# A change to a kernel

A Trainium2 kernel in raw Bass. Each change is traced through the code before it is run; then its result is given, and at the end why.

## The inputs

From the reference program:

~~~python
kernel_name = 'mk_prb_d1_jaxref_r8_63418c'
_drawn_inputs = setup_inputs
def setup_inputs(seed: int=0):
    np.random.seed(seed)
    _w = jnp.asarray
    def _L0_attn_setup():
        import jax, jax.numpy as jnp
        import numpy as np
        import math
        D_MODEL = 128
        NUM_HEADS = 16
        THETA = 10000.0
        def _rope(x, theta):
            n, d_k = (x.shape[-2], x.shape[-1])
            powers = jnp.arange(0, d_k, 2, dtype=jnp.float32) / d_k
            freqs = 1.0 / theta ** powers
            t = jnp.arange(n, dtype=jnp.float32)
            angles = jnp.outer(t, freqs)
            cos = jnp.cos(angles).astype(x.dtype)
            sin = jnp.sin(angles).astype(x.dtype)
            x_even = x[..., 0::2]
            x_odd = x[..., 1::2]
            rot_even = x_even * cos - x_odd * sin
            rot_odd = x_even * sin + x_odd * cos
            return jnp.stack([rot_even, rot_odd], axis=-1).reshape(x.shape)
        key = jax.random.key(seed)
        ks = jax.random.split(key, 5)
        B, N, D = (2, 256, D_MODEL)
        std = math.sqrt(2.0 / (D + D))
        x = jax.random.normal(ks[0], (B, N, D), dtype=jnp.float32)
        wq = jax.random.normal(ks[1], (D, D), dtype=jnp.float32) * std
        wk = jax.random.normal(ks[2], (D, D), dtype=jnp.float32) * std
        wv = jax.random.normal(ks[3], (D, D), dtype=jnp.float32) * std
        wo = jax.random.normal(ks[4], (D, D), dtype=jnp.float32) * std
        return {'x': x, 'wq': wq, 'wk': wk, 'wv': wv, 'wo': wo}
    _L0_attn_in = _L0_attn_setup()
    def _L0_ffn_setup():
        import jax, jax.numpy as jnp
        import numpy as np
        B, S, K, N = (8, 1024, 128, 128)
        key = jax.random.key(seed)
        k1, k2, k3, k4 = jax.random.split(key, 4)
        x = jax.random.normal(k1, (B, S, K), dtype=jnp.float32)
        CB = jnp.clip(jnp.round(jax.random.normal(k2, (N, K), dtype=jnp.float32) * 42.0), -127.0, 127.0)
        SCB = jax.random.uniform(k3, (N,), dtype=jnp.float32, minval=0.5, maxval=2.0)
        bias = jax.random.normal(k4, (N,), dtype=jnp.float32) * 0.02
        return {'x': x, 'CB': CB, 'SCB': SCB, 'bias': bias}
    _L0_ffn_in = _L0_ffn_setup()
    _d = {'L0_attn_x': _L0_attn_in['x'], 'L0_attn_wq': _L0_attn_in['wq'], 'L0_attn_wk': _L0_attn_in['wk'], 'L0_attn_wv': _L0_attn_in['wv'], 'L0_attn_wo': _L0_attn_in['wo'], 'L0_ffn_CB': _L0_ffn_in['CB'], 'L0_ffn_SCB': _L0_ffn_in['SCB'], 'L0_ffn_bias': _L0_ffn_in['bias']}
    _x0 = _d['L0_attn_x']
    _d['L0_attn_x'] = jax.random.normal(jax.random.fold_in(jax.random.key(seed), 1), (2, 1024, 128), dtype=_x0.dtype)
    del _x0
    return _d
def setup_inputs(seed=0):
    import zlib
    import numpy as np
    out = dict(_drawn_inputs(seed))
    spreads = {}
    factors = {'L0_attn_wq': 2.761, 'L0_attn_wk': 2.711, 'L0_ffn_bias': 8.0}
    for name, (base, spread) in spreads.items():
        noise = np.random.default_rng([zlib.crc32(name.encode()), seed]).standard_normal(out[name].shape)
        drawn = base * np.exp(spread * noise) if base else spread * noise
        out[name] = jnp.asarray(drawn.astype(out[name].dtype))
    for name, factor in factors.items():
        out[name] = (out[name] * factor).astype(out[name].dtype)
    return out
~~~

## The kernel

This version passes the check below. Parts that the changes do not touch are left out, as marked.

~~~python
from contextlib import ExitStack
import numpy as np
import concourse.bass as bass
from concourse import mybir
P = 128
BATCH, SEQ, DM = 2, 1024, 128
HEADS, DH = 16, 8
TILES = BATCH * SEQ // P
TPB = SEQ // P
HALF = 512
QUAD = 4
QUADS = BATCH * HEADS // QUAD
SLOTS = 3
PARTS = 3
GROUP = PARTS * DH
STACK = PARTS * GROUP
SHIFT = STACK
NSHIFT = 2
SCALE = float(1.0 / np.sqrt(np.float32(DH)))
EPS = 1e-5
LOWEST = -3.0e38
TWO_MINUS_ONES = float(np.frombuffer(np.array([0xBF80BF80], np.uint32).tobytes(), np.float32)[0])
F32 = mybir.dt.float32
BF16 = mybir.dt.bfloat16
ALU = mybir.AluOpType
ACT = mybir.ActivationFunctionType
FULL, D0, D1, D2 = range(4)
STEPS = [(D0, 0, 0), (D1, 0, None), (D2, 0, None)]
STEPS += [(FULL, 1, kb) for kb in range(4)]
STEPS += [(D0, 1, 4), (D1, 1, None), (D2, 1, None)]
NSTEPS = len(STEPS)
BANKS = [2 if kind == D2 else 4 for kind, _, _ in STEPS]
BANK_END = [sum(BANKS[:s + 1]) for s in range(NSTEPS)]
NBANKS = sum(BANKS)
MASKS = [{FULL: 0, D0: 1, D1: 2, D2: 1}[kind] for kind, _, _ in STEPS]
MASK_END = [sum(MASKS[:s + 1]) for s in range(NSTEPS)]
NMASKS = sum(MASKS)
LAST = {0: 2, 1: 9}
FIRST = {0: 0, 1: 3}
LAG = 2
B_RING = 3
STRIP = 32
P_RING = 5
UNITS = []
for t in range(TPB):
    together = {0: 4, 1: 4, 2: 2, 3: 2}.get(t, 1)
    UNITS += [(t, range(j, j + together)) for j in range(0, QUAD, together)]
NUNITS = len(UNITS)
HALF_UNITS = sum(t < TPB // 2 for t, _ in UNITS)
UNIT_BANK = [0, 1, 2, 5, 6, 9, 9, 10, 12, 14, 15, 17, 18, 20, 21, 23, 24, 25, 27, 28, 31, 31]
FIRST_UNIT_BANK = [-1] * 14 + [2, 3, 5, 7, 7, 9, 9, 9]
VALUE_BANK = [10, 13, 16, 20, 23, 26, 30, 33, 38, 42]
LAST_VALUE_BANK = [10, 12, 15, 20, 22, 25, 28, 33, 37, 39]
def unit_place(u, j):
    t, heads = UNITS[u]
    w = (t + 1) * P
    pitch = HALF if len(heads) == 2 else 256 if t == 1 else w
    return (j - heads[0]) * pitch, w
GROUPS = TILES // 2
EARLY = {10: 0, 14: 1, 18: 2, 22: 3, 26: 4, 29: 5}
TURN_BACK, PROJECT = 4, 6
TASKS = [("late", 4), ("late", 5), ("v", 0), ("v", 1), ("ffn", 0), ("ffn", 1), ("late", 6), ("late", 7)]
FIRST_TASKS = 3
TASK_AFTER = {0: (3, 0), 1: (3, 1), 3: (4, 0), 4: (4, 1), 5: (5, 0), 6: (5, 1), 8: (6, 0), 9: (6, 1), 11: (7, 0), 12: (7, 1)}
LATE = 4
def attention_ffn_kernel(nc, x, weights, rope, scb, bias, out):
    ctx = ExitStack()
    with ctx:
        def sb(name, shape, dt):
            return ctx.enter_context(nc.sbuf_tensor(name, shape, dt))
        def sem(name):
            return ctx.enter_context(nc.semaphore(name))
# ... lines 73 to 84 left out
        ident = sb("ident", [P, P], F32)
# ... lines 86 to 91 left out
        qs = sb("qs", [P, SLOTS, 2, QUAD, HALF], BF16)
        ks = sb("ks", [P, SLOTS, 2, QUAD, HALF], BF16)
        ring = sb("ring", [P, P_RING, QUAD * HALF], F32)
        mx = sb("mx", [P, 2, 16], F32)
        shifts = sb("shifts", [P, 2, 32], BF16)
        shiftsT = sb("shiftsT", [32, 2, P], BF16)
        ot = sb("ot", [P, QUADS, SEQ], F32)
        rden = sb("rden", [P, 2, 2 * HEADS], F32)
        on = sb("on", [P, 2, 2 * DM], F32)
# ... lines 101 to 103 left out
        def part(c, n):
            return parts[:, (c // 2) % 2, PARTS * (c % 2) + n, :]
        masked_scores = prod[:, :, :, :].rearrange("p u m q -> p u (m q)")
        y_sb = xn
        psA = ctx.enter_context(nc.psum_tensor("psA", [P, 4 * HALF], F32))
        psB = ctx.enter_context(nc.psum_tensor("psB", [P, B_RING * HALF], F32))
        psV = ctx.enter_context(nc.psum_tensor("psV", [P, HALF], F32))
        scratch = (nc.dram_tensor("q_scratch", [HEADS, PARTS + 2, DH, BATCH * SEQ], BF16),
                   nc.dram_tensor("k_scratch", [HEADS, PARTS, DH, BATCH * SEQ], BF16))
        def bank_a(n):
            return psA[:, n * HALF:(n + 1) * HALF]
        def bank_b(n):
            return psB[:, n * HALF:(n + 1) * HALF]
        def round_bank(r, w):
            if r % 2:
                return bank_a(w)
            return bank_b(w) if w < 3 else psV[:, :]
        def task_bank(n, m):
            return round_bank(0, 2 * (n % 2) + m)
        def turn_bank(g):
            return bank_a(g) if g < 2 else task_bank(1, g - 2)
        def raw(c, m):
            if c < LATE + 2:
                at = 8 * (c % 2) + 4 * m
                return xn[:, at:at + 4, :].rearrange("p t d -> p (t d)")
            at = (2 * (c % 2) + m) * HALF
            return xnT[:, at:at + HALF]
        ffn_sb = ot[:, 2:4, :]
        def result_bank(g, n):
            if g < GROUPS - 2:
                return bank_a(n)
            late = g - (GROUPS - 2)
            return bank_a(2 * late + n) if n < 2 else round_bank(0, 2 * late + n - 2)
# ... lines 137 to 161 left out
        task_filled = sem("task_filled")
        task_saved = sem("task_saved")
# ... lines 164 to 168 left out
        a_filled = sem("a_filled")
        a_drained = sem("a_drained")
        split_step = sem("split_step")
        shift_split = sem("shift_split")
        shift_turned = [sem(f"shift_turned{h}") for h in range(2)]
        shift_in = [sem(f"shift_in{h}") for h in range(2)]
        b_filled = sem("b_filled")
        exp_done = sem("exp_done")
# ... lines 177 to 187 left out
        y_out = sem("y_out")
        def wait(eng, semaphore, value):
            if value > 0:
                eng.wait_ge(semaphore, value)
        def stack_loaded(i):
            return 16 * (2 * PARTS * (i // SLOTS + 1) + i // SLOTS)
        ROUND_DMAS = 2 * PARTS + 2
        block = ctx.enter_context(nc.Block())
        @block.sync
        def _(sp):
            xv = x.rearrange("(t p) d -> p t d", p=P)
            for g in range(4):
                sp.dma_start(x_sb[:, 4 * g:4 * g + 4, :], xv[:, 4 * g:4 * g + 4, :]).then_inc(x_in[g], 16)
            for half in range(2):
                cols = slice(half * HALF, (half + 1) * HALF)
                sp.dma_start(rope_sb[:, :, cols], rope[:, :, cols]).then_inc(rope_in[half], 16)
            def store_part(c, n):
                tok = c // 2 * HALF
                sp.wait_ge((part1, part2, part3)[n], c + 1)
                for m in (n, PARTS + n) if c % 2 == 0 and n < 2 else (n,):
                    sp.dma_start(scratch[c % 2][:, m, :, tok:tok + HALF], part(c, n)).then_inc(scratch_out[c // 2], 16)
            def store_parts(r):
                for n in range(PARTS):
                    for c in (2 * r, 2 * r + 1):
                        store_part(c, n)
            def load_stack(i, hf):
                slot, heads, tok = i % SLOTS, slice((i % 4) * QUAD, (i % 4 + 1) * QUAD), (i // 4) * SEQ + hf * HALF
                ready = stack_in[slot][hf]
                for g in range(PARTS):
                    for source, first, stack in ((scratch[0], g, qs), (scratch[1], 0, ks)):
                        sp.dma_start(stack[g * GROUP:(g + 1) * GROUP, slot, hf, :, :],
                                     source[heads, first:first + PARTS, :, tok:tok + HALF]
                                     .rearrange("h p d t -> (p d) h t")).then_inc(ready, 16)
                if i >= SLOTS:
                    sp.dma_start(qs[SHIFT:SHIFT + NSHIFT, slot, hf, :, :],
                                 qs[SHIFT + NSHIFT:SHIFT + 2 * NSHIFT, slot, hf, :, :]).then_inc(ready, 16)
            def store_shifts(i, hf):
                slot = i % SLOTS
                sp.wait_ge(shift_turned[hf], 4 * (i + 1))
                sp.dma_start(qs[SHIFT:SHIFT + NSHIFT, slot, hf, :, :].rearrange("r h (t q) -> r (h t) q", q=P),
                             shiftsT[:, hf, :]).then_inc(shift_in[hf], 16)
            store_parts(0)
            sp.wait_ge(pads0_ready, 2)
            sp.wait_ge(scratch_out[0], 16 * ROUND_DMAS)
            load_stack(0, 0)
            store_parts(1)
            sp.wait_ge(scratch_out[1], 16 * ROUND_DMAS)
            load_stack(0, 1)
            sp.wait_ge(pads_ready, 4)
            load_stack(1, 0)
            load_stack(1, 1)
            store_shifts(0, 0)
            load_stack(2, 0)
            load_stack(2, 1)
            store_shifts(0, 1)
            for i in range(1, QUADS):
                store_shifts(i, 0)
                store_shifts(i, 1)
                if i in (1, 2):
                    store_parts(i + 1)
                if i + 2 < QUADS and i + 2 >= SLOTS:
                    if i == 2:
                        for r in range(2, 4):
                            sp.wait_ge(scratch_out[r], 16 * ROUND_DMAS)
                    sp.wait_ge(b_filled, i * NBANKS)
                    load_stack(i + 2, 0)
                    load_stack(i + 2, 1)
            ov = out.rearrange("(t p) d -> p t d", p=P)
            for g in range(GROUPS):
                sp.wait_ge(y_ready, g + 1)
                sp.dma_start(ov[:, 2 * g:2 * g + 2, :], y_sb[:, 2 * g:2 * g + 2, :]).then_inc(y_out, 16)
            sp.wait_ge(y_out, 16 * GROUPS)
        @block.gpsimd
        def _(pool):
            pool.memset(ident[:, :], 0.0).then_inc(ident_ready, 1)
            pool.wait_ge(ident_ready, 1)
            pool.affine_select(out=ident[:, :], in_=ident[:, :], compare_op=ALU.not_equal, fill=1.0, base=0,
                               pattern=[[-1, P]], channel_multiplier=1).then_inc(ident_ready, 1)
            pool.memset(exponent[:, :], -0.5).then_inc(rstd_step, 1)
            def pads(stack, slot, value, ready):
                pool.memset(stack[:, slot, :, :, :].rearrange("p a h t -> p (a h t)").bitcast(F32), value)\
                    .then_inc(ready, 1)
# ... lines 270 to 282 left out
            pads(ks, 1, TWO_MINUS_ONES, pads_ready)
            def third_part(c):
                pool.wait_ge(part2, c + 1)
                if c >= LATE:
                    pool.wait_ge(scratch_out[c // 2 - 2], 16 * ROUND_DMAS)
                left = rest[:, c % 2, :] if c < LATE else raw(c, 1)
                pool.tensor_tensor(part(c, 2), left, part(c, 1), ALU.subtract).then_inc(part3, 1)
            def rotate(c, m):
                n, cols = c - LATE, slice((c // 2 % 2) * HALF, (c // 2 % 2 + 1) * HALF)
                if m < 2:
                    pool.wait_ge(task_saved, TASKS.index(("late", c)) + 1)
                    pool.tensor_tensor(raw(c, m), raw(c, m), rope_sb[:, m, cols], ALU.mult).then_inc(late_step, 1)
                else:
                    pool.wait_ge(late_step, 2 * n + 2)
                    pool.tensor_tensor(raw(c, 0), raw(c, 0), raw(c, 1), ALU.add).then_inc(late_rotated, 1)
            def leave(c):
                pool.wait_ge(part1, c + 1)
                pool.tensor_tensor(raw(c, 1), raw(c, 0), part(c, 0), ALU.subtract).then_inc(late_rest, 1)
            third_part(0)
            third_part(1)
# ... lines 303 to 305 left out
            pads(ks, 2, TWO_MINUS_ONES, pads_ready)
            for half in range(2):
                pool.wait_ge(rope_in[half], 16)
            def copy_v(i, hf):
                tiles, ch = (i // 4) * TPB + hf * 4, (i % 4) * (QUAD * DH)
                src = v_all[:, tiles:tiles + 4, ch:ch + QUAD * DH].rearrange("p t (h d) -> p t h d", d=DH)
                pool.tensor_copy(va[:, hf * 4:hf * 4 + 4, :, 0:DH], src).then_inc(va_ready, 1)
            def mask(i, s):
                kind = STEPS[s][0]
                buf = ring[:, s % P_RING, :]
                pool.wait_ge(exp_done, i * NBANKS + BANK_END[s])
                if kind == D2:
                    views = [buf[:, 0:QUAD * 256].rearrange("p (h q) -> p h q", h=QUAD)[:, :, 0:P]]
                else:
                    blocks = buf.rearrange("p (h k q) -> p h k q", h=QUAD, k=4)
                    views = [blocks[:, :, k, :] for k in ((0,) if kind == D0 else (0, 3))]
                for view in views:
                    pool.affine_select(out=view, in_=view, compare_op=ALU.is_ge, fill=0.0, base=0,
                                       pattern=[[0, QUAD], [1, P]], channel_multiplier=-1).then_inc(masked, 1)
            def add_ffn(n):
                if n == 0:
                    pool.wait_ge(xn_ready, TILES)
                    pool.wait_ge(task_saved, TASKS.index(("ffn", 1)) + 1)
                tiles = slice(4 * n, 4 * n + 4)
                pool.tensor_tensor(x_sb[:, tiles, :].rearrange("p t d -> p (t d)"),
                                   x_sb[:, tiles, :].rearrange("p t d -> p (t d)"),
                                   ffn_sb[:, n // 2, (n % 2) * HALF:(n % 2 + 1) * HALF], ALU.add).then_inc(xb_ready, 1)
# ... lines 333 to 336 left out
            pool.wait_ge(cb_scaled, 2)
            pool.tensor_tensor(w_sb[:, 6, :], w_sb[:, 6, :], scb_sb[:, :], ALU.mult).then_inc(cb_scaled, 1)
            pool.memset(va[:, :, :, DH:DH + 1], 1.0).then_inc(cb_scaled, 1)
            rotate(4, 0)
            rotate(4, 1)
            rotate(4, 2)
            for i in range(QUADS):
                wait(pool, pv_done, i * NSTEPS - 3)
                if i == 0:
                    pool.wait_ge(task_saved, TASKS.index(("v", 1)) + 1)
                copy_v(i, 0)
                mask(i, 0)
                if i == 1:
                    third_part(4)
                if i == 2:
                    leave(7)
                mask(i, 1)
                if i == 1:
                    third_part(5)
                if i == 2:
                    third_part(6)
                wait(pool, pv_done, i * NSTEPS)
                copy_v(i, 1)
                mask(i, 2)
                if i == 2:
                    third_part(7)
                if i == 0:
                    rotate(5, 0)
                    rotate(5, 1)
                    rotate(5, 2)
                    leave(4)
                    rotate(6, 0)
                    rotate(6, 1)
                if i == 1:
                    rotate(7, 0)
                    rotate(7, 1)
                    rotate(7, 2)
                    leave(6)
                    add_ffn(0)
                    add_ffn(1)
                mask(i, 7)
                if i == 0:
                    leave(5)
                if i == 1:
                    add_ffn(2)
                mask(i, 8)
                if i == 0:
                    rotate(6, 2)
                if i == 1:
                    add_ffn(3)
                mask(i, 9)
        @block.scalar
        def _(act):
            act.dma_start(w_sb[:, 0:4, :], weights[:, 0:4, :]).then_inc(w_in, 16)
            act.wait_ge(x_in[3], 16)
            act.dma_start(w_sb[:, 4:7, :], weights[:, 4:7, :]).then_inc(w_late_in, 16)
            act.dma_start(scb_sb[:, :], scb.partition_broadcast(P)).then_inc(vec_in, 16)
            act.dma_start(bias_sb[:, :], bias.partition_broadcast(P)).then_inc(vec_in, 16)
            act.wait_ge(w_in, 16)
            act.activation(w_sb[:, 0:2, :], w_sb[:, 0:2, :], ACT.Copy, scale=SCALE).then_inc(wq_scaled, 1)
            def turned_rows(g):
                act.wait_ge(xn_turned, g + 1)
                act.activation(xnT[:, g * HALF:(g + 1) * HALF], turn_bank(g), ACT.Copy).then_inc(xnT_ready, 1)
            def parts_of(c, n):
                if c < LATE:
                    act.wait_ge((rotated, rest1)[n], c + 1)
                    source = (rot, rest)[n][:, c % 2, :]
                else:
                    act.wait_ge((late_rotated, late_rest)[n], c - LATE + 1)
                    act.wait_ge(scratch_out[c // 2 - 2], 16 * ROUND_DMAS)
                    source = raw(c, n)
                act.activation(part(c, n), source, ACT.Copy).then_inc((part1, part2)[n], 1)
            def save_task(n):
                kind, c = TASKS[n]
                act.wait_ge(task_filled, n + 1)
                for m in range(2):
                    if kind == "late":
                        dst = raw(c, m)
                    elif kind == "v":
                        dst = v_all[:, 8 * c + 4 * m:8 * c + 4 * m + 4, :].rearrange("p t d -> p (t d)")
                    else:
                        dst = ffn_sb[:, c, m * HALF:(m + 1) * HALF]
                    last = act.activation(dst, task_bank(n, m), ACT.Copy)
                last.then_inc(task_saved, 1)
            turned_rows(0)
            turned_rows(1)
# ... lines 423 to 426 left out
                if r == 0:
                    turned_rows(2)
                    turned_rows(3)
            for n in range(len(TASKS)):
                save_task(n)
            def exps(i, s, then=None):
                wait(act, pv_done, i * NSTEPS + s - P_RING + 1)
                for n in range(BANK_END[s] - BANKS[s], BANK_END[s]):
                    k = n - (BANK_END[s] - BANKS[s])
                    act.wait_ge(b_filled, i * NBANKS + n + 1)
                    act.activation(ring[:, s % P_RING, k * HALF:(k + 1) * HALF], bank_b(n % B_RING), ACT.Exp)\
                        .then_inc(exp_done, 1)
                    if then:
                        then(n)
            def save(i, hf):
                act.wait_ge(pv_done, i * NSTEPS + LAST[hf] + 1)
                act.activation(ot[:, i, hf * HALF:(hf + 1) * HALF], psV[:, :], ACT.Copy).then_inc(ot_saved, 1)
            PARTS_AFTER = {(0, 2): (4, 0), (0, 8): (5, 0), (0, 9): (4, 1), (1, 0): (5, 1), (1, 3): (6, 0), (1, 7): (7, 0),
                           (1, 9): (6, 1), (2, 3): (7, 1)}
            def body(i):
                for s in range(NSTEPS):
                    exps(i, s)
                    if (i, s) in PARTS_AFTER:
                        parts_of(*PARTS_AFTER[i, s])
                    if s == LAG - 1 and i > 0:
                        save(i - 1, 1)
                    if s == LAST[0] + LAG:
                        save(i, 0)
            def copy_turned(g):
                act.wait_ge(on_turned, g + 1)
                if g >= 2:
                    act.wait_ge(y_filled, g - 1)
                act.activation(onT[:, g % 2, :], result_bank(g, 2)[:, 0:2 * P], ACT.Copy).then_inc(onT_ready, 1)
            last = QUADS - 1
            for i in range(last):
                body(i)
            def beside(n):
                if n == VALUE_BANK[LAST[1]] - NBANKS + 1:
                    save(last - 1, 1)
                if n == LAST_VALUE_BANK[LAST[0]] + 1:
                    save(last, 0)
                if n - TURN_BACK in EARLY:
                    copy_turned(EARLY[n - TURN_BACK])
# ... lines 470 to 475 left out
        def _(dve):
            def statistics(g):
                dve.wait_ge(x_in[g], 16)
                for t in range(4 * g, 4 * g + 4):
                    last = dve.bn_stats(stats[:, t, :], x_sb[:, t, :])
                last.then_inc(ln_step, 1)
                dve.wait_ge(ln_step, 2 * g + 1)
                for t in range(4 * g, 4 * g + 4):
                    last = dve.bn_aggr(mv[:, t, :], stats[:, t, :])
                last.then_inc(ln_step, 1)
            def normalise(g):
                dve.wait_ge(rstd_ready, g + 1)
                for t in range(4 * g, 4 * g + 4):
                    dve.tensor_scalar(xn[:, t, :], x_sb[:, t, :], mv[:, t, 0:1], rstd[:, t:t + 1],
                                      ALU.subtract, ALU.mult).then_inc(xn_ready, 1)
# ... lines 491 to 500 left out
            def leave(c):
                dve.wait_ge(part1, c + 1)
                if c >= 2:
                    dve.wait_ge(part3, c - 1)
                dve.tensor_tensor(rest[:, c % 2, :], rot[:, c % 2, :], part(c, 0),
                                  ALU.subtract).then_inc(rest1, 1)
            for c in range(LATE):
                r, w = divmod(c, 2)
# ... lines 509 to 520 left out
            def maximum(i, u):
                t, heads = UNITS[u]
                dve.wait_ge(a_filled, i * NUNITS + u + 1)
                for j in heads:
                    at, w = unit_place(u, j)
                    col = j * 4 + t % 4
                    last = dve.tensor_tensor_reduce(masked_scores[:, u % 2, at:at + w],
                                                    psA[:, (u % 2) * SEQ + at:(u % 2) * SEQ + at + w],
                                                    cmask[:, SEQ - w:SEQ], 1.0, LOWEST, ALU.add, ALU.max,
                                                    mx[:, t // 4, col:col + 1])
                last.then_inc(a_drained, 1)
            def turn_shifts(i, hf):
                n = 2 * i + hf
                dve.wait_ge(a_drained, i * NUNITS + (NUNITS if hf else HALF_UNITS))
                dve.tensor_copy(shifts[:, hf, 0:16], mx[:, hf, :]).then_inc(split_step, 1)
                dve.wait_ge(split_step, n + 1)
                dve.tensor_tensor(shifts[:, hf, 16:32], mx[:, hf, :], shifts[:, hf, 0:16], ALU.subtract).then_inc(shift_split, 1)
                dve.wait_ge(shift_split, n + 1)
                wait(dve, shift_in[hf], 16 * i)
                for blk in range(4):
                    rows = slice(32 * blk, 32 * blk + 32)
                    dve.transpose(shiftsT[:, hf, rows], shifts[rows, hf, :]).then_inc(shift_turned[hf], 1)
            dve.wait_ge(cmask_ready, 2)
            for i in range(QUADS):
                for u in range(NUNITS):
                    maximum(i, u)
                    if u == HALF_UNITS - 1:
                        turn_shifts(i, 0)
                turn_shifts(i, 1)
            dve.wait_ge(part3, 8)
            def normalise_heads(g):
                dve.wait_ge(o_turned, g + 1)
                both = psA[:, 0:SEQ] if g < GROUPS - 1 else psA[:, SEQ:2 * SEQ]
                heads = both.rearrange("p (h c) -> p h c", c=32)
                if g >= 2:
                    dve.wait_ge(on_turned, g - 1)
                dve.reciprocal(rden[:, g % 2, :], heads[:, :, DH]).then_inc(recip_ready, 1)
                dve.wait_ge(recip_ready, g + 1)
                dve.tensor_tensor(on[:, g % 2, :].rearrange("p (h d) -> p h d", d=DH), heads[:, :, 0:DH],
                                  rden[:, g % 2, :].unsqueeze(2).to_broadcast([P, 2 * HEADS, DH]),
                                  ALU.mult).then_inc(on_ready, 1)
            def result(g):
                dve.wait_ge(y_filled, g + 1)
                dve.tensor_tensor(y_sb[:, 2 * g:2 * g + 2, :].rearrange("p t d -> p (t d)"),
                                  result_bank(g, 3)[:, 0:2 * P],
                                  x_sb[:, 2 * g:2 * g + 2, :].rearrange("p t d -> p (t d)"),
                                  ALU.add).then_inc(y_ready, 1)
# ... lines 568 to 582 left out
        def _(pe):
            pe.wait_ge(ident_ready, 2)
            def turn_rows(g):
                for t in range(4 * g, 4 * g + 4):
                    pe.wait_ge(xn_ready, t + 1)
                    mm = pe.transpose(turn_bank(g)[:, (t % 4) * P:(t % 4 + 1) * P], xn[:, t, :], ident[:, :])
                mm.then_inc(xn_turned, 1)
            def project_round(r):
                pe.wait_ge(xnT_ready, r + 1)
                for w in range(4):
                    mm = pe.matmul(round_bank(r, w), w_sb[:, w, :], xnT[:, r * HALF:(r + 1) * HALF],
                                   start=True, stop=True)
                    if w % 2:
                        mm.then_inc(projected, 1)
            turn_rows(0)
            turn_rows(1)
# ... lines 599 to 604 left out
            def task(n, m):
                kind, c = TASKS[n]
                if m == 0:
                    pe.wait_ge(xnT_ready, 4 if n else 3)
                    if n >= 2:
                        pe.wait_ge(task_saved, n - 1)
                    if kind == "v":
                        pe.wait_ge(w_late_in, 16)
                    if kind == "ffn":
                        pe.wait_ge(cb_scaled, 4)
                if kind == "late":
                    mm = pe.matmul(task_bank(n, m), w_sb[:, 2 * (c % 2) + m, :],
                                   xnT[:, (c // 2) * HALF:(c // 2 + 1) * HALF], start=True, stop=True)
                else:
                    for t in range(4):
                        at = (TPB * c + 4 * m + t) * P
                        mm = pe.matmul(task_bank(n, m)[:, t * P:(t + 1) * P], xnT[:, at:at + P],
                                       w_sb[:, 4 if kind == "v" else 6, :], start=True, stop=True)
                if m == 1:
                    mm.then_inc(task_filled, 1)
            def stack(tensor, i, j, start, size):
                half, at = divmod(start, HALF)
                return tensor[:, i % SLOTS, half, j, at:at + size]
            def score_tile(psum, at, size, keys, queries):
                for strip in range(0, P, STRIP):
                    mm = pe.matmul(psum[strip:strip + STRIP, at:at + size], keys[:, strip:strip + STRIP], queries,
                                   start=True, stop=True)
                return mm
            def scores(i, u):
                t, heads = UNITS[u]
                if u in (0, HALF_UNITS):
                    pe.wait_ge(stack_in[i % SLOTS][u // HALF_UNITS], stack_loaded(i))
                wait(pe, a_drained, i * NUNITS + u - 1)
                for j in heads:
                    at, w = unit_place(u, j)
                    for k in range(0, w, HALF):
                        size = min(HALF, w - k)
                        mm = score_tile(psA, (u % 2) * SEQ + at + k, size, stack(qs, i, j, t * P, P), stack(ks, i, j, k, size))
                mm.then_inc(a_filled, 1)
            def shifted(i, s, k):
                kind, hf, kb = STEPS[s]
                n = BANK_END[s] - BANKS[s] + k
                wait(pe, exp_done, i * NBANKS + n - B_RING + 1)
                if k == 0 and s == FIRST[hf]:
                    pe.wait_ge(shift_in[hf], (i + 1) * 16)
                if kind in (FULL, D0):
                    pieces = [(0, k, kb, 0)]
                elif kind == D1:
                    pieces = [(0, k, 4 * hf + 1, P), (3 * P, k, 4 * hf + 3, 3 * P)]
                else:
                    pieces = [(0, 2 * k, 4 * hf + 2, 2 * P), (2 * P, 2 * k + 1, 4 * hf + 2, 2 * P)]
                for col, j, b, q0 in pieces:
                    size = HALF - q0
                    mm = score_tile(bank_b(n % B_RING), col, size, stack(ks, i, j, b * P, P), stack(qs, i, j, hf * HALF + q0, size))
                mm.then_inc(b_filled, 1)
            def values(i, s):
                kind, hf, kb = STEPS[s]
                if kind == FULL:
                    pe.wait_ge(exp_done, i * NBANKS + BANK_END[s])
                else:
                    pe.wait_ge(masked, i * NMASKS + MASK_END[s])
                if s == FIRST[hf]:
                    wait(pe, ot_saved, 2 * i + hf)
                if s == 0 or s == 7:
                    pe.wait_ge(va_ready, 2 * i + (s == 7) + 1)
                if kind in (FULL, D0):
                    pieces = [(kb, 0, HALF, 0)]
                elif kind == D1:
                    pieces = [(4 * hf + 1, P, HALF, 0), (4 * hf + 3, 3 * P, HALF, 3 * P)]
                else:
                    pieces = [(4 * hf + 2, 2 * P, 256, 0)]
                for b, q0, pitch, at in pieces:
                    for j in range(QUAD):
                        src = ring[:, s % P_RING, j * pitch + at:j * pitch + at + HALF - q0]
                        mm = pe.matmul(psV[32 * j:32 * j + 32, q0:HALF], va[:, b, j, :], src,
                                       start=(s == FIRST[hf]), stop=(s == LAST[hf]))
                mm.then_inc(pv_done, 1)
            def body(i, then=None):
                last = i == QUADS - 1
                for s in range(NSTEPS):
                    for k in range(BANKS[s]):
                        n = BANK_END[s] - BANKS[s] + k
                        shifted(i, s, k)
                        for u in range(NUNITS):
                            if i == 0 and FIRST_UNIT_BANK[u] == n:
                                scores(0, u)
                            if i > 0 and UNIT_BANK[u] == NBANKS + n:
                                scores(i, u)
                        for u in range(NUNITS):
                            if not last and max(UNIT_BANK[u], 0 if i else FIRST_UNIT_BANK[-1]) == n:
                                scores(i + 1, u)
                        for v in range(NSTEPS):
                            if (LAST_VALUE_BANK if last else VALUE_BANK)[v] == n:
                                values(i, v)
                            elif VALUE_BANK[v] == NBANKS + n and i > 0:
                                values(i - 1, v)
                        if then:
                            then(n)
            for n in range(FIRST_TASKS):
                for m in range(2):
                    task(n, m)
            pe.wait_ge(products, 8)
            for u in range(FIRST_UNIT_BANK.count(-1)):
                scores(0, u)
                if u in TASK_AFTER:
                    task(*TASK_AFTER[u])
            pe.wait_ge(task_saved, len(TASKS))
            for i in range(QUADS - 1):
                body(i)
            def turn(g, m, quads=range(4)):
                b, q = divmod(2 * g, TPB)
                if m == 0 and 0 in quads:
                    if g == 0:
                        pe.wait_ge(a_drained, QUADS * NUNITS)
                    elif g < GROUPS - 1:
                        pe.wait_ge(on_ready, g)
# ... lines 721 to 729 left out
                if m == 1 and 3 in quads:
                    mm.then_inc(o_turned, 1)
            def turn_back(g):
                pe.wait_ge(on_ready, g + 1)
                if 0 < g < GROUPS - 2:
                    pe.wait_ge(onT_ready, g)
                for m in range(2):
                    mm = pe.transpose(result_bank(g, 2)[:, m * P:(m + 1) * P], on[:, g % 2, m * P:(m + 1) * P],
                                      ident[:, :])
                mm.then_inc(on_turned, 1)
            def project(g):
                pe.wait_ge(onT_ready, g + 1)
                if 0 < g < GROUPS - 2:
                    pe.wait_ge(y_ready, g)
                for m in range(2):
                    mm = pe.matmul(result_bank(g, 3)[:, m * P:(m + 1) * P], onT[:, g % 2, m * P:(m + 1) * P],
                                   w_sb[:, 5, :], start=True, stop=True)
                mm.then_inc(y_filled, 1)
            def early(n):
                if n - PROJECT in EARLY:
                    project(EARLY[n - PROJECT])
                if n - TURN_BACK in EARLY:
                    turn_back(EARLY[n - TURN_BACK])
                for m in range(2):
                    if n - m in EARLY:
                        turn(EARLY[n - m], m)
                    if n == NBANKS - 2 + m:
                        turn(GROUPS - 2, m, range(3))
# ... lines 758 to 781 left out
def kernel(L0_attn_x, L0_attn_wq, L0_attn_wk, L0_attn_wv, L0_attn_wo, L0_ffn_CB, L0_ffn_SCB, L0_ffn_bias):
# ... lines 783 to 796 left out
    args = [nc.dram_tensor(n, a.shape, mybir.dt.from_np(a.dtype), kind="ExternalInput").ap() for n, a in arrays.items()]
    y = nc.dram_tensor("y", (BATCH * SEQ, DM), F32, kind="ExternalOutput").ap()
# ... lines 799 to 802 left out
~~~

## The check

Each version is built for the chip and then run in the instruction-level simulator with its race detector on. The run must end, and the outputs must be finite and agree with the reference within bounds. A version can fail by a data race, a semaphore race, a deadlock, NaN or inf, wrong values, a read of memory that it has not written, or a refusal by the build. The simulator fills memory that was never written with NaN and refuses most reads of bytes that still belong to an earlier tile.

## Change 1, to the kernel above

~~~diff
--- before.py
+++ after.py
@@ -47,10 +47,14 @@
     UNITS += [(t, range(j, j + together)) for j in range(0, QUAD, together)]
 NUNITS = len(UNITS)
 HALF_UNITS = sum(t < TPB // 2 for t, _ in UNITS)
-UNIT_BANK = [0, 1, 2, 5, 6, 9, 9, 10, 12, 14, 15, 17, 18, 20, 21, 23, 24, 25, 27, 28, 31, 31]
-FIRST_UNIT_BANK = [-1] * 14 + [2, 3, 5, 7, 7, 9, 9, 9]
-VALUE_BANK = [10, 13, 16, 20, 23, 26, 30, 33, 38, 42]
+UNIT_BANK = [-5, -3, -1, 0, 3, 4, 5, 9, 10, 10, 11, 13, 13, 16, 18, 20, 20, 22, 23, 24, 27, 28]
+MAXIMA_BANK = [13, 33]
+VALUE_BANK = [10, 13, 16, 20, 23, 27, 31, 36, 40, 43]
 LAST_VALUE_BANK = [10, 12, 15, 20, 22, 25, 28, 33, 37, 39]
+def unit_bank(i, u):
+    return max(NBANKS * (i - 1) + UNIT_BANK[u], -1) if i else -1
+def ring_place(i, n):
+    return NBANKS * i + n + sum(NBANKS * b + m < NBANKS * i + n for b in range(QUADS - 1) for m in MAXIMA_BANK)
 def unit_place(u, j):
     t, heads = UNITS[u]
     w = (t + 1) * P
@@ -59,9 +63,11 @@
 GROUPS = TILES // 2
 EARLY = {10: 0, 14: 1, 18: 2, 22: 3, 26: 4, 29: 5}
 TURN_BACK, PROJECT = 4, 6
-TASKS = [("late", 4), ("late", 5), ("v", 0), ("v", 1), ("ffn", 0), ("ffn", 1), ("late", 6), ("late", 7)]
+TASKS = [("late", 4), ("late", 5), ("v", 0), ("v", 1), ("ffn", 0), ("ffn", 1), ("late", 6), ("max", 0), ("late", 7),
+         ("max", 1)]
 FIRST_TASKS = 3
-TASK_AFTER = {0: (3, 0), 1: (3, 1), 3: (4, 0), 4: (4, 1), 5: (5, 0), 6: (5, 1), 8: (6, 0), 9: (6, 1), 11: (7, 0), 12: (7, 1)}
+TASK_AFTER = {0: (3, 0), 1: (3, 1), 3: (4, 0), 4: (4, 1), 5: (5, 0), 6: (5, 1), 8: (6, 0), 9: (6, 1), 11: (7, 0), 12: (8, 0),
+              13: (8, 1)}
 LATE = 4
 def attention_ffn_kernel(nc, x, weights, rope, scb, bias, out):
     ctx = ExitStack()
@@ -93,8 +99,8 @@
         ks = sb("ks", [P, SLOTS, 2, QUAD, HALF], BF16)
         ring = sb("ring", [P, P_RING, QUAD * HALF], F32)
         mx = sb("mx", [P, 2, 16], F32)
-        shifts = sb("shifts", [P, 2, 32], BF16)
-        shiftsT = sb("shiftsT", [32, 2, P], BF16)
+        maxT = sb("maxT", [16, 2, P], F32)
+        shiftsT = sb("shiftsT", [16, 2, 2, P], BF16)
         ot = sb("ot", [P, QUADS, SEQ], F32)
         rden = sb("rden", [P, 2, 2 * HEADS], F32)
         on = sb("on", [P, 2, 2 * DM], F32)
@@ -170,7 +176,7 @@
         a_drained = sem("a_drained")
         split_step = sem("split_step")
         shift_split = sem("shift_split")
-        shift_turned = [sem(f"shift_turned{h}") for h in range(2)]
+        max_saved = sem("max_saved")
         shift_in = [sem(f"shift_in{h}") for h in range(2)]
         b_filled = sem("b_filled")
         exp_done = sem("exp_done")
@@ -191,6 +197,7 @@
                 eng.wait_ge(semaphore, value)
         def stack_loaded(i):
             return 16 * (2 * PARTS * (i // SLOTS + 1) + i // SLOTS)
+        SHIFT_DMAS = 2
         ROUND_DMAS = 2 * PARTS + 2
         block = ctx.enter_context(nc.Block())
         @block.sync
@@ -223,9 +230,10 @@
                                  qs[SHIFT + NSHIFT:SHIFT + 2 * NSHIFT, slot, hf, :, :]).then_inc(ready, 16)
             def store_shifts(i, hf):
                 slot = i % SLOTS
-                sp.wait_ge(shift_turned[hf], 4 * (i + 1))
-                sp.dma_start(qs[SHIFT:SHIFT + NSHIFT, slot, hf, :, :].rearrange("r h (t q) -> r (h t) q", q=P),
-                             shiftsT[:, hf, :]).then_inc(shift_in[hf], 16)
+                sp.wait_ge(shift_split, 2 * i + hf + 1)
+                for r in range(NSHIFT):
+                    sp.dma_start(qs[SHIFT + r:SHIFT + r + 1, slot, hf, :, :].rearrange("r h (t q) -> r (h t) q", q=P),
+                                 shiftsT[:, hf, r, :]).then_inc(shift_in[hf], 16)
             store_parts(0)
             sp.wait_ge(pads0_ready, 2)
             sp.wait_ge(scratch_out[0], 16 * ROUND_DMAS)
@@ -239,17 +247,18 @@
             store_shifts(0, 0)
             load_stack(2, 0)
             load_stack(2, 1)
+            store_parts(2)
             store_shifts(0, 1)
             for i in range(1, QUADS):
                 store_shifts(i, 0)
+                if i == 1:
+                    store_parts(3)
                 store_shifts(i, 1)
-                if i in (1, 2):
-                    store_parts(i + 1)
-                if i + 2 < QUADS and i + 2 >= SLOTS:
+                if i + 2 < QUADS:
                     if i == 2:
                         for r in range(2, 4):
                             sp.wait_ge(scratch_out[r], 16 * ROUND_DMAS)
-                    sp.wait_ge(b_filled, i * NBANKS)
+                    sp.wait_ge(b_filled, ring_place(i, 0))
                     load_stack(i + 2, 0)
                     load_stack(i + 2, 1)
             ov = out.rearrange("(t p) d -> p t d", p=P)
@@ -306,6 +315,14 @@
             pads(ks, 2, TWO_MINUS_ONES, pads_ready)
             for half in range(2):
                 pool.wait_ge(rope_in[half], 16)
+            def split_maxima(i, hf):
+                n = 2 * i + hf
+                high, low = shiftsT[:, hf, 0, :], shiftsT[:, hf, 1, :]
+                pool.wait_ge(max_saved, n + 1)
+                wait(pool, shift_in[hf], i * (16 * SHIFT_DMAS))
+                pool.tensor_copy(high, maxT[:, hf, :]).then_inc(split_step, 1)
+                pool.wait_ge(split_step, n + 1)
+                pool.tensor_tensor(low, maxT[:, hf, :], high, ALU.subtract).then_inc(shift_split, 1)
             def copy_v(i, hf):
                 tiles, ch = (i // 4) * TPB + hf * 4, (i % 4) * (QUAD * DH)
                 src = v_all[:, tiles:tiles + 4, ch:ch + QUAD * DH].rearrange("p t (h d) -> p t h d", d=DH)
@@ -313,7 +330,7 @@
             def mask(i, s):
                 kind = STEPS[s][0]
                 buf = ring[:, s % P_RING, :]
-                pool.wait_ge(exp_done, i * NBANKS + BANK_END[s])
+                pool.wait_ge(exp_done, ring_place(i, BANK_END[s] - 1) + 1)
                 if kind == D2:
                     views = [buf[:, 0:QUAD * 256].rearrange("p (h q) -> p h q", h=QUAD)[:, :, 0:P]]
                 else:
@@ -337,53 +354,43 @@
             pool.wait_ge(cb_scaled, 2)
             pool.tensor_tensor(w_sb[:, 6, :], w_sb[:, 6, :], scb_sb[:, :], ALU.mult).then_inc(cb_scaled, 1)
             pool.memset(va[:, :, :, DH:DH + 1], 1.0).then_inc(cb_scaled, 1)
-            rotate(4, 0)
-            rotate(4, 1)
-            rotate(4, 2)
+            def rotate_all(c):
+                for m in range(3):
+                    rotate(c, m)
+            rotate_all(4)
+            rotate_all(5)
+            split_maxima(0, 0)
+            leave(4)
+            leave(5)
+            third_part(4)
+            third_part(5)
+            rotate_all(6)
+            rotate_all(7)
+            split_maxima(0, 1)
             for i in range(QUADS):
                 wait(pool, pv_done, i * NSTEPS - 3)
                 if i == 0:
                     pool.wait_ge(task_saved, TASKS.index(("v", 1)) + 1)
                 copy_v(i, 0)
                 mask(i, 0)
-                if i == 1:
-                    third_part(4)
-                if i == 2:
-                    leave(7)
                 mask(i, 1)
-                if i == 1:
-                    third_part(5)
-                if i == 2:
-                    third_part(6)
                 wait(pool, pv_done, i * NSTEPS)
                 copy_v(i, 1)
                 mask(i, 2)
-                if i == 2:
+                if i + 1 < QUADS:
+                    split_maxima(i + 1, 0)
+                if i == 0:
+                    leave(6)
+                    leave(7)
+                    third_part(6)
                     third_part(7)
-                if i == 0:
-                    rotate(5, 0)
-                    rotate(5, 1)
-                    rotate(5, 2)
-                    leave(4)
-                    rotate(6, 0)
-                    rotate(6, 1)
                 if i == 1:
-                    rotate(7, 0)
-                    rotate(7, 1)
-                    rotate(7, 2)
-                    leave(6)
-                    add_ffn(0)
-                    add_ffn(1)
+                    for n in range(4):
+                        add_ffn(n)
                 mask(i, 7)
-                if i == 0:
-                    leave(5)
-                if i == 1:
-                    add_ffn(2)
                 mask(i, 8)
-                if i == 0:
-                    rotate(6, 2)
-                if i == 1:
-                    add_ffn(3)
+                if i + 1 < QUADS:
+                    split_maxima(i + 1, 1)
                 mask(i, 9)
         @block.scalar
         def _(act):
@@ -409,6 +416,11 @@
             def save_task(n):
                 kind, c = TASKS[n]
                 act.wait_ge(task_filled, n + 1)
+                if kind == "max":
+                    act.activation(maxT[:, c, :], task_bank(n, 0)[0:16, 0:P], ACT.Copy).then_inc(max_saved, 1)
+                    act.wait_ge(max_saved, c + 1)
+                    act.sem_inc(task_saved, 1)
+                    return
                 for m in range(2):
                     if kind == "late":
                         dst = raw(c, m)
@@ -427,25 +439,39 @@
                 if r == 0:
                     turned_rows(2)
                     turned_rows(3)
-            for n in range(len(TASKS)):
+            for n in range(len(TASKS) - 1):
                 save_task(n)
+            for n in range(2):
+                parts_of(4, n)
+                parts_of(5, n)
+            save_task(len(TASKS) - 1)
+            def save_maxima(i, hf):
+                e = ring_place(i - 1, MAXIMA_BANK[hf]) + 1
+                act.wait_ge(b_filled, e + 1)
+                act.wait_ge(shift_split, 2 * i + hf - 1)
+                act.activation(maxT[:, hf, :], bank_b(e % B_RING)[0:16, 0:P], ACT.Copy).then_inc(max_saved, 1)
+                act.wait_ge(max_saved, 2 * i + hf + 1)
+                act.sem_inc(exp_done, 1)
             def exps(i, s, then=None):
                 wait(act, pv_done, i * NSTEPS + s - P_RING + 1)
                 for n in range(BANK_END[s] - BANKS[s], BANK_END[s]):
                     k = n - (BANK_END[s] - BANKS[s])
-                    act.wait_ge(b_filled, i * NBANKS + n + 1)
-                    act.activation(ring[:, s % P_RING, k * HALF:(k + 1) * HALF], bank_b(n % B_RING), ACT.Exp)\
+                    e = ring_place(i, n)
+                    act.wait_ge(b_filled, e + 1)
+                    act.activation(ring[:, s % P_RING, k * HALF:(k + 1) * HALF], bank_b(e % B_RING), ACT.Exp)\
                         .then_inc(exp_done, 1)
                     if then:
                         then(n)
             def save(i, hf):
                 act.wait_ge(pv_done, i * NSTEPS + LAST[hf] + 1)
                 act.activation(ot[:, i, hf * HALF:(hf + 1) * HALF], psV[:, :], ACT.Copy).then_inc(ot_saved, 1)
-            PARTS_AFTER = {(0, 2): (4, 0), (0, 8): (5, 0), (0, 9): (4, 1), (1, 0): (5, 1), (1, 3): (6, 0), (1, 7): (7, 0),
-                           (1, 9): (6, 1), (2, 3): (7, 1)}
+            PARTS_AFTER = {(0, 2): (6, 0), (0, 3): (7, 0), (0, 5): (6, 1), (0, 6): (7, 1)}
             def body(i):
+                def turned(n):
+                    if n in MAXIMA_BANK:
+                        save_maxima(i + 1, MAXIMA_BANK.index(n))
                 for s in range(NSTEPS):
-                    exps(i, s)
+                    exps(i, s, then=turned)
                     if (i, s) in PARTS_AFTER:
                         parts_of(*PARTS_AFTER[i, s])
                     if s == LAG - 1 and i > 0:
@@ -529,24 +555,10 @@
                                                     cmask[:, SEQ - w:SEQ], 1.0, LOWEST, ALU.add, ALU.max,
                                                     mx[:, t // 4, col:col + 1])
                 last.then_inc(a_drained, 1)
-            def turn_shifts(i, hf):
-                n = 2 * i + hf
-                dve.wait_ge(a_drained, i * NUNITS + (NUNITS if hf else HALF_UNITS))
-                dve.tensor_copy(shifts[:, hf, 0:16], mx[:, hf, :]).then_inc(split_step, 1)
-                dve.wait_ge(split_step, n + 1)
-                dve.tensor_tensor(shifts[:, hf, 16:32], mx[:, hf, :], shifts[:, hf, 0:16], ALU.subtract).then_inc(shift_split, 1)
-                dve.wait_ge(shift_split, n + 1)
-                wait(dve, shift_in[hf], 16 * i)
-                for blk in range(4):
-                    rows = slice(32 * blk, 32 * blk + 32)
-                    dve.transpose(shiftsT[:, hf, rows], shifts[rows, hf, :]).then_inc(shift_turned[hf], 1)
             dve.wait_ge(cmask_ready, 2)
             for i in range(QUADS):
                 for u in range(NUNITS):
                     maximum(i, u)
-                    if u == HALF_UNITS - 1:
-                        turn_shifts(i, 0)
-                turn_shifts(i, 1)
             dve.wait_ge(part3, 8)
             def normalise_heads(g):
                 dve.wait_ge(o_turned, g + 1)
@@ -612,6 +624,9 @@
                         pe.wait_ge(w_late_in, 16)
                     if kind == "ffn":
                         pe.wait_ge(cb_scaled, 4)
+                if kind == "max":
+                    turn_maxima(0, c, task_bank(n, 0)).then_inc(task_filled, 1)
+                    return
                 if kind == "late":
                     mm = pe.matmul(task_bank(n, m), w_sb[:, 2 * (c % 2) + m, :],
                                    xnT[:, (c // 2) * HALF:(c // 2 + 1) * HALF], start=True, stop=True)
@@ -641,12 +656,21 @@
                         size = min(HALF, w - k)
                         mm = score_tile(psA, (u % 2) * SEQ + at + k, size, stack(qs, i, j, t * P, P), stack(ks, i, j, k, size))
                 mm.then_inc(a_filled, 1)
+            def turn_maxima(i, hf, to):
+                pe.wait_ge(a_drained, i * NUNITS + (NUNITS if hf else HALF_UNITS))
+                return pe.matmul(to[0:16, 0:P], mx[:, hf, :], ident[:, :], start=True, stop=True)
+            def turn_in_ring(i, hf):
+                e = ring_place(i - 1, MAXIMA_BANK[hf]) + 1
+                wait(pe, exp_done, e - B_RING + 1)
+                turn_maxima(i, hf, bank_b(e % B_RING)).then_inc(b_filled, 1)
             def shifted(i, s, k):
                 kind, hf, kb = STEPS[s]
                 n = BANK_END[s] - BANKS[s] + k
-                wait(pe, exp_done, i * NBANKS + n - B_RING + 1)
+                e = ring_place(i, n)
+                out_bank = bank_b(e % B_RING)
+                wait(pe, exp_done, e - B_RING + 1)
                 if k == 0 and s == FIRST[hf]:
-                    pe.wait_ge(shift_in[hf], (i + 1) * 16)
+                    pe.wait_ge(shift_in[hf], (i + 1) * (16 * SHIFT_DMAS))
                 if kind in (FULL, D0):
                     pieces = [(0, k, kb, 0)]
                 elif kind == D1:
@@ -655,12 +679,12 @@
                     pieces = [(0, 2 * k, 4 * hf + 2, 2 * P), (2 * P, 2 * k + 1, 4 * hf + 2, 2 * P)]
                 for col, j, b, q0 in pieces:
                     size = HALF - q0
-                    mm = score_tile(bank_b(n % B_RING), col, size, stack(ks, i, j, b * P, P), stack(qs, i, j, hf * HALF + q0, size))
+                    mm = score_tile(out_bank, col, size, stack(ks, i, j, b * P, P), stack(qs, i, j, hf * HALF + q0, size))
                 mm.then_inc(b_filled, 1)
             def values(i, s):
                 kind, hf, kb = STEPS[s]
                 if kind == FULL:
-                    pe.wait_ge(exp_done, i * NBANKS + BANK_END[s])
+                    pe.wait_ge(exp_done, ring_place(i, BANK_END[s] - 1) + 1)
                 else:
                     pe.wait_ge(masked, i * NMASKS + MASK_END[s])
                 if s == FIRST[hf]:
@@ -685,14 +709,12 @@
                     for k in range(BANKS[s]):
                         n = BANK_END[s] - BANKS[s] + k
                         shifted(i, s, k)
-                        for u in range(NUNITS):
-                            if i == 0 and FIRST_UNIT_BANK[u] == n:
-                                scores(0, u)
-                            if i > 0 and UNIT_BANK[u] == NBANKS + n:
-                                scores(i, u)
-                        for u in range(NUNITS):
-                            if not last and max(UNIT_BANK[u], 0 if i else FIRST_UNIT_BANK[-1]) == n:
-                                scores(i + 1, u)
+                        for ahead in (i + 1, i + 2):
+                            for u in range(NUNITS):
+                                if ahead < QUADS and unit_bank(ahead, u) == i * NBANKS + n:
+                                    scores(ahead, u)
+                        if n in MAXIMA_BANK and not last:
+                            turn_in_ring(i + 1, MAXIMA_BANK.index(n))
                         for v in range(NSTEPS):
                             if (LAST_VALUE_BANK if last else VALUE_BANK)[v] == n:
                                 values(i, v)
@@ -704,10 +726,13 @@
                 for m in range(2):
                     task(n, m)
             pe.wait_ge(products, 8)
-            for u in range(FIRST_UNIT_BANK.count(-1)):
-                scores(0, u)
-                if u in TASK_AFTER:
-                    task(*TASK_AFTER[u])
+            for i in range(2):
+                for u in range(NUNITS):
+                    if unit_bank(i, u) < 0:
+                        scores(i, u)
+                        if i == 0 and u in TASK_AFTER:
+                            task(*TASK_AFTER[u])
+            task(len(TASKS) - 1, 0)
             pe.wait_ge(task_saved, len(TASKS))
             for i in range(QUADS - 1):
                 body(i)
~~~

### Trace

1. The diff, hunk by hunk.
 - Constants: new `UNIT_BANK`, `MAXIMA_BANK`, `VALUE_BANK`, `unit_bank` and `ring_place`; `FIRST_UNIT_BANK` goes.
 - `TASKS` gains two "max" entries (ten tasks); `TASK_AFTER` is renumbered.
 - Buffers: `maxT` is new, `shiftsT` becomes [16,2,2,128], `shifts` goes. Semaphore `shift_turned` is replaced by `max_saved`.
 - SP: two shift DMAs per half (`SHIFT_DMAS`), `store_parts` earlier, `b_filled` threshold by `ring_place`.
 - Pool: `split_maxima`, with rotations and parts moved earlier.
 - ACT: max branch in `save_task`, `save_maxima`, new `PARTS_AFTER`, exps by `ring_place`.
 - DVE: `turn_shifts` goes.
 - PE: `turn_maxima`, `turn_in_ring`, ring indices, score schedule, preamble.

2. Ring numbering. `BANK_END` is 4,8,10,14,18,22,26,30,34,36, so `NBANKS` is 36. `ring_place(0,13)` = 13, the turn takes 14, `ring_place(0,14)` = 15; `ring_place(0,33)` = 34, the turn 35, `ring_place(0,34)` = 36; `ring_place(1,0)` = 38. Body 7 has no turns, and `range(QUADS - 1)` agrees. PE issues the turn right after `shifted` at n=13 or 33; ACT's `then=turned` saves it right after that exp. Both use `ring_place(...)+1`, so every `b_filled` position is consumed in order.

3. Can PE overwrite a maxima bank before ACT reads it? The next user of that bank waits `exp_done` at e-2, and the slot's count comes from `act.sem_inc(exp_done, 1)`. A bare sequencer increment is no completion signal, the Trainium skill warns in its PSUM page. Here `act.wait_ge(max_saved, 2 * i + hf + 1)` stands before it, and the copy itself raises `max_saved`. ACT is strict FIFO, so earlier exps have finished too; the increment cannot overtake them. The same pattern serves `task_saved`.

4. Who protects `mx` now that `turn_shifts` is gone? It used to copy on DVE, in order with the maxima. PE now reads `mx[:, hf, :]` after `a_drained` reaches i*22+6 or i*22+22. Half 0 is units 0 to 5 (1+1+2+2), which write all 16 columns. Next overwrite: for i=0 half 0, `maximum(1,0)` waits `a_filled` 23, raised by `scores(1,0)`, issued after task 7 on PE. For later i, the half 0 turn is at n=13 and the next quad's unit 0 at n=31; the half 1 turn is at 33 and the next unit 6 at n=5 of the following body. Matmuls finish in program order, so the `a_filled` wait orders the overwrite.

5. Are all maxima drained by their turn, or does PE wait on itself? Unit 5 of quad i+1 comes at n=4, unit 21 at n=28; turns at 13 and 33 follow. Units -5,-3,-1 land at n=31,33,35 of the body before through `ahead` = i+2; for quad 1 they clamp to -1 and run in the preamble. Quad 0 all clamps to -1. Every unit is issued once, in order. `task(7,0)` follows unit 11, `task(9,0)` follows `scores(1,2)`. No cycle.

6. Task banks. Task 7 uses `bank_b(2)` after `task_saved` 6, task 9 the same after 8; task 8 uses banks 0 and 1 after 7. PE waits all ten before the bodies. `index(("late", 7))` becomes 8 and rotation waits 9, consistently.

7. Preamble across engines. ACT saves tasks 0 to 8, runs parts (4,0),(5,0),(4,1),(5,1), then task 9. Pool rotates 4 and 5, splits (0,0) on `max_saved` 1, leaves 4 and 5, third parts, rotates 6 and 7, splits (0,1). ACT's (5,1) needs `leave(5)`, which needs `max_saved` 1, already given by task 7. `store_parts(2)` needs third parts 4 and 5, both done here. Stack 2 is loaded before them. No ring closes.

8. Body 0 parts: ACT does (6,0) after step 2, (7,0) after step 3, and (6,1) after step 5 needs Pool's `leave(6)`, placed after `split_maxima(1,0)`, which bank 13 feeds. Then (7,1) follows step 6, and third parts precede `mask(0,7)`. SP's `store_parts(3)` sits after `store_shifts(1,0)`; it delays `store_shifts(1,1)`, needed only at n=10 of body 1. The part buffers are guarded by `scratch_out[c // 2 - 2]`.

9. Buffers of the split. `maxT`: `save_maxima` waits `shift_split` 2i+hf-1, exactly the previous same-half split. `shiftsT`: Pool waits `shift_in[hf]` at 32*i, both earlier DMAs complete. The low part waits `split_step`. SP waits `shift_split` n+1. PE waits (i+1)*32, the full sum, so mixed completions cannot satisfy it early. Engines are legal: Pool touches only SBUF, ACT reads PSUM.

10. Does a shift land in `qs` while scores still need zero there? Half 0 queries are read only by t<4; half 1 by t>=4. `store_shifts` follows the drain of those units through the max chain. Row order: `maxT` row j*4+t%4 matches "(h t)", high to row 72, low to 73, and -1 keys subtract both. The element counts are 16*128 on both sides of each DMA.

11. Values. `VALUE_BANK` places 7, 8, 9 at n=0, 4, 7 of the next body. Ring reuse: step 2 of the next body starts at 44 and needs value 7 (36); step 3 at 46 needs 8 (40); step 4 at 50 needs 9 (43). `save(i,1)` follows exp 7, and value 9 is issued at n=7, before value 0 at 10. In the last body `beside` computes 43-36+1 = 8. Value 3 at 20 waits `save(i,0)`, after bank 17, with value 2 at 16. All meet.

12. Stack reuse: `load_stack(i+2)` waits every bank of quad i-1. Quad 3's scores begin at body 1, n=31, past `b_filled` 38. `add_ffn` finishes before `mask(2,2)` on Pool, hence before `save(2,0)` overwrites `ot[:,2]`.

13. Arithmetic: `pe.matmul(to[0:16, 0:P], mx, ident)` gives the fp32 transpose; `start=True` overwrites, and only rows 0 to 15 are read. SBUF growth is about 1.4 KiB per partition.

14. Left out: lines 470 to 475, 568 to 582, 721 to 729 and 758 to 781, partly the tail. `turn_back(6)` into `bank_b(0)` is reached through `on_ready`, whose turn must await the final output save, so old counts there are not judged.

15. Weighing: no fault found. The riskiest new access is the reuse of the ring bank holding the maxima, closed by the `max_saved` wait before `act.sem_inc(exp_done, 1)`. The remaining risk is in unseen tail lines and in the detector's view of that increment. The forecast is a pass.

Verdict before the run: it passes the check (chance of passing: 83 in 100).

### Result

The version passed the check.

## Why change 1 passed

A near version failed with a data race:

~~~text
PsumBankConflict: PSUM bank conflict (core 0): DVE READ(psA) and the earlier PE WRITE(psA) both use PSUM bank 3, partitions 0-31, and nothing orders them: the earlier instruction is PE instruction #141 and engine DVE is only synchronized with PE instructions through #140.
Prior Instruction I-2226 :  PE Matmult wait:S[a_drained]>=6 out=[dt.float32@psA_set+1920:[[2048, 16], [1, 128]]] in=[dt.float32@ident_set:[[128, 128], [1, 128]], dt.float32@mx_set:[[32, 128], [1, 16]]] start_tensor_calc=True stop_tensor_calc=True tile_size=(128, 32) tile_position=(0, 0)  update:S[max_turned]++1
[cut]
~~~

From that version to this one (the hunks that bear on the fault; 9 others are left out):

~~~diff
--- before.py
+++ after.py
@@ -118,7 +121,4 @@
         def bank_b(n):
             return psB[:, n * HALF:(n + 1) * HALF]
-        def turned_maxima(hf):
-            at = (1 - hf) * SEQ + SEQ - P
-            return psA[0:16, at:at + P]
         def round_bank(r, w):
             if r % 2:
@@ -436,23 +440,24 @@
                     turned_rows(2)
                     turned_rows(3)
-            def save_maxima(i, hf):
-                act.wait_ge(max_turned, 2 * i + hf + 1)
-                wait(act, shift_split, 2 * i + hf - 1)
-                act.activation(maxT[:, hf, :], turned_maxima(hf), ACT.Copy).then_inc(max_saved, 1)
-            for n in range(6):
+            for n in range(len(TASKS) - 1):
                 save_task(n)
-            save_maxima(0, 0)
-            save_task(6)
-            save_task(7)
             for n in range(2):
                 parts_of(4, n)
                 parts_of(5, n)
-            save_maxima(0, 1)
+            save_task(len(TASKS) - 1)
+            def save_maxima(i, hf):
+                e = ring_place(i - 1, MAXIMA_BANK[hf]) + 1
+                act.wait_ge(b_filled, e + 1)
+                act.wait_ge(shift_split, 2 * i + hf - 1)
+                act.activation(maxT[:, hf, :], bank_b(e % B_RING)[0:16, 0:P], ACT.Copy).then_inc(max_saved, 1)
+                act.wait_ge(max_saved, 2 * i + hf + 1)
+                act.sem_inc(exp_done, 1)
             def exps(i, s, then=None):
                 wait(act, pv_done, i * NSTEPS + s - P_RING + 1)
                 for n in range(BANK_END[s] - BANKS[s], BANK_END[s]):
                     k = n - (BANK_END[s] - BANKS[s])
-                    act.wait_ge(b_filled, i * NBANKS + n + 1)
-                    act.activation(ring[:, s % P_RING, k * HALF:(k + 1) * HALF], bank_b(n % B_RING), ACT.Exp)\
+                    e = ring_place(i, n)
+                    act.wait_ge(b_filled, e + 1)
+                    act.activation(ring[:, s % P_RING, k * HALF:(k + 1) * HALF], bank_b(e % B_RING), ACT.Exp)\
                         .then_inc(exp_done, 1)
                     if then:
@@ -620,4 +625,7 @@
                     if kind == "ffn":
                         pe.wait_ge(cb_scaled, 4)
+                if kind == "max":
+                    turn_maxima(0, c, task_bank(n, 0)).then_inc(task_filled, 1)
+                    return
                 if kind == "late":
                     mm = pe.matmul(task_bank(n, m), w_sb[:, 2 * (c % 2) + m, :],
@@ -643,8 +651,4 @@
                     pe.wait_ge(stack_in[i % SLOTS][u // HALF_UNITS], stack_loaded(i))
                 wait(pe, a_drained, i * NUNITS + u - 1)
-                if u == 4:
-                    wait(pe, max_saved, 2 * i)
-                if u == 18:
-                    pe.wait_ge(max_saved, 2 * i + 1)
                 for j in heads:
                     at, w = unit_place(u, j)
@@ -653,15 +657,17 @@
                         mm = score_tile(psA, (u % 2) * SEQ + at + k, size, stack(qs, i, j, t * P, P), stack(ks, i, j, k, size))
                 mm.then_inc(a_filled, 1)
-                if u == 1 and i > 0:
-                    turn_maxima(i - 1, 1)
-                if u == HALF_UNITS + 1:
-                    turn_maxima(i, 0)
-            def turn_maxima(i, hf):
+            def turn_maxima(i, hf, to):
                 pe.wait_ge(a_drained, i * NUNITS + (NUNITS if hf else HALF_UNITS))
-                pe.matmul(turned_maxima(hf), mx[:, hf, :], ident[:, :], start=True, stop=True).then_inc(max_turned, 1)
+                return pe.matmul(to[0:16, 0:P], mx[:, hf, :], ident[:, :], start=True, stop=True)
+            def turn_in_ring(i, hf):
+                e = ring_place(i - 1, MAXIMA_BANK[hf]) + 1
+                wait(pe, exp_done, e - B_RING + 1)
+                turn_maxima(i, hf, bank_b(e % B_RING)).then_inc(b_filled, 1)
             def shifted(i, s, k):
                 kind, hf, kb = STEPS[s]
                 n = BANK_END[s] - BANKS[s] + k
-                wait(pe, exp_done, i * NBANKS + n - B_RING + 1)
+                e = ring_place(i, n)
+                out_bank = bank_b(e % B_RING)
+                wait(pe, exp_done, e - B_RING + 1)
                 if k == 0 and s == FIRST[hf]:
                     pe.wait_ge(shift_in[hf], (i + 1) * (16 * SHIFT_DMAS))
~~~

The place most likely to break was where PE puts the transposed maxima while DVE still reads scores.

The near version wrote them to `psA[0:16, at:at + P]`; for `hf` 0, `at` is 1920, the `psA_set+1920` of the message, in bank 3. That matmul waited `a_drained` 6 and was issued right after unit `HALF_UNITS + 1` = 7. Unit 7 (t=4, width 640) occupies psA columns 1024 to 1663, so its maximum also reads bank 3. The columns are disjoint but the bank is shared, on partitions 0-31. DVE's wait for `a_filled` 8 reaches only unit 7's matmuls, so nothing orders the turn with that read. The DVE side is cut from the message, so unit 7 is likely, not named.

The rule comes from the message and from the Trainium skill's PSUM page: two engines must be ordered by bank and quadrant, not by address.

Now the turn writes `bank_b`: `task_bank(n, 0)` for quad 0, `bank_b(e % B_RING)` later. DVE's maxima read only psA. The ring bank is held by `wait(pe, exp_done, e - B_RING + 1)`, and `save_maxima` counts it read only after its `max_saved` wait.

On a chip. No chip run of this version is shown, and a pass in the simulator leaves that open.

The trace in hindsight. Steps 2, 3 and 6 decided it: the turn takes its own ring position or task bank, and the next writer waits for ACT's copy. One wording in step 2 is wrong: PE does not issue the turn right after `shifted`. At n=13 the printed loop first issues units 11 and 12 of quad i+1, and at n=33 unit 1 of quad i+2 where that quad exists. Those units raise `a_filled`, not `b_filled`, so the ring order of step 2 stands. Recounted: `ring_place(0,34)` = 36, `ring_place(1,0)` = 38, value places 0, 4 and 7, 1408 bytes of growth. The trace never said outright that leaving psA keeps the turn out of DVE's score banks; that follows from the ring positions of step 2 and the `bank_b(2)` of step 6. Step 14 left the tail to unprinted lines. The pass settles, for the simulator, the doubt about that tail and about `act.sem_inc(exp_done, 1)` in the detector.

To carry over. When a change places a small PE result in unused columns of a PSUM bank that another engine reads, check that the write is ordered with every read of that bank and quadrant, including reads of scores issued just before it.
